# A change to a kernel

A Trainium2 kernel in Tile for eight cores. Each change is traced through the code before it is run; then its result is given, and at the end why.

## The inputs

From the reference program:

~~~python
kernel_name = 'mk_cond_seq_d1_seqx_r2_8b4419'
_drawn_inputs = setup_float32
def setup_float32(seed: int=0):
    np.random.seed(seed)
    _w = jnp.asarray
    def _rec_inputs():
        import jax
        import jax.numpy as jnp
        _rk = jax.random.key(0)
        x = -0.0003929 + 0.9999 * jax.random.normal(jax.random.fold_in(_rk, 1), (4, 1024, 512), jnp.float32)
        _lenS = 1024 - jax.random.randint(jax.random.fold_in(_rk, 7), (4,), 0, max(1, 1024 // 4) + 1, jnp.int32)
        _lenS2 = 1024 - jax.random.randint(jax.random.fold_in(_rk, 8), (4,), 0, max(1, 1024 // 4) + 1, jnp.int32)
        cond_256 = -0.0209273 + 1.04763 * jax.random.normal(jax.random.fold_in(_rk, 11), (4, 128), jnp.float32)
        return (x, cond_256)
    x, cond_256 = _rec_inputs()
    def _L0_cond_setup():
        import jax, jax.numpy as jnp
        import numpy as np
        EPS = 1e-06
        def act_quant(x):
            scale = 127.0 / jnp.clip(jnp.max(jnp.abs(x), axis=-1, keepdims=True), 1e-05, None)
            return jnp.clip(jnp.round(x * scale), -128.0, 127.0) / scale
        def weight_quant(w):
            scale = 1.0 / jnp.clip(jnp.mean(jnp.abs(w)), 1e-05, None)
            return jnp.clip(jnp.round(w * scale), -1.0, 1.0) / scale
        key = jax.random.key(0)
        k0, k1, k2, k3, k4 = jax.random.split(key, 5)
        B, S, D, FF, C = (4, 2048, 512, 2048, 128)
        return {'x': jax.random.normal(k0, (B, S, D), jnp.float32), 'cond': jax.random.normal(k1, (B, C), jnp.float32), 'norm_w': jax.random.normal(k2, (D, C), jnp.float32) * 0.02, 'up_w': jax.random.normal(k3, (2 * FF, D), jnp.float32) * 0.02, 'down_w': jax.random.normal(k4, (D, FF), jnp.float32) * 0.02}
    _L0_cond_all = _L0_cond_setup()
    _L0_cond_in = {k: v for k, v in _L0_cond_all.items() if k in ('norm_w', 'up_w', 'down_w')}
    del _L0_cond_all
    return {'x': x, 'cond_256': cond_256, 'L0_cond_norm_w': _L0_cond_in['norm_w'], 'L0_cond_up_w': _L0_cond_in['up_w'], 'L0_cond_down_w': _L0_cond_in['down_w']}
def setup_float32(seed=0):
    import zlib
    import numpy as np
    out = dict(_drawn_inputs(seed))
    spreads = {}
    factors = {}
    for name, (base, spread) in spreads.items():
        noise = np.random.default_rng([zlib.crc32(name.encode()), seed]).standard_normal(out[name].shape)
        drawn = base * np.exp(spread * noise) if base else spread * noise
        out[name] = jnp.asarray(drawn.astype(out[name].dtype))
    for name, factor in factors.items():
        out[name] = (out[name] * factor).astype(out[name].dtype)
    return out
def setup_inputs():
    return {k: jnp.asarray(v).astype(jnp.bfloat16) for k, v in setup_float32(0).items()}
~~~

## The kernel

This version passes the check below.

~~~python
import concourse.bass as bass
from concourse import mybir
from concourse.libnrt import PhysicalAddress, logical_to_physical_core_id
from concourse.replica_groups import get_dma_mask_from_physical
from concourse.masks import make_identity
ACT = mybir.ActivationFunctionType
ALU = mybir.AluOpType
BF16 = mybir.dt.bfloat16
F32 = mybir.dt.float32
I8 = mybir.dt.int8
U16 = mybir.dt.uint16
X = mybir.AxisListType.X
D = 512
FF = 2048
T = 512
KD = D // 128
NV = FF // 128
NT = T // 128
SPLIT = 12
EPS = 1e-6
def input_shard_spec():
    return {
        "x": (("core_a", "core_b"), "hbm", None),
        "cond_256": (("core_a", "core_b"), None),
    }
def kernel(tc, ins, outs):
    nc = tc.nc
    x = ins["x"][:, :, :].flatten_outer_dims()
    cond, nw, up, dn = ins["cond_256"], ins["L0_cond_norm_w"], ins["L0_cond_up_w"], ins["L0_cond_down_w"]
    out = outs[0][:, :, :].flatten_outer_dims()
    from contextlib import ExitStack
    with ExitStack() as es:
        cst = es.enter_context(tc.tile_pool(name="cst", bufs=1))
        wk = es.enter_context(tc.tile_pool(name="wk", bufs=3))
        pu = es.enter_context(tc.tile_pool(name="pu", bufs=2, space=bass.MemoryType.PSUM))
        pm = es.enter_context(tc.tile_pool(name="pm", bufs=2, space=bass.MemoryType.PSUM))
        xs = []
        for t in range(NT):
            xt = cst.tile([128, D], BF16, name=f"x{t}")
            nc.scalar.dma_start(out=xt[:], in_=x[t * 128:(t + 1) * 128, :])
            xs.append(xt)
        condb = cst.tile([128, 128], BF16, name="condb")
        nc.gpsimd.dma_start(out=condb[:], in_=cond[0:1, :].to_broadcast([128, 128]))
        nws = cst.tile([128, KD, 128], BF16, name="nws")
        nc.gpsimd.dma_start(out=nws[:], in_=nw[:, :].rearrange("(k p) c -> p k c", p=128))
        wv, wg = {}, {}
        def load_up(v0, n):
            a = cst.tile([128, KD, n * 128], BF16, name=f"wv{v0}")
            b = cst.tile([128, KD, n * 128], BF16, name=f"wg{v0}")
            nc.sync.dma_start_transpose(out=a[:], in_=up[v0 * 128:(v0 + n) * 128, :])
            nc.sync.dma_start_transpose(out=b[:], in_=up[FF + v0 * 128:FF + (v0 + n) * 128, :])
            for i in range(n):
                wv[v0 + i] = (a, i)
                wg[v0 + i] = (b, i)
        load_up(0, 1)
        load_up(1, 1)
        for v0 in range(2, NV, 2):
            load_up(v0, 2)
        dT = []
        for c in range(4):
            d = cst.tile([128, 4, D], BF16, name=f"dT{c}")
            nc.sync.dma_start_transpose(out=d[:], in_=dn[:, c * 512:(c + 1) * 512])
            dT.append(d)
        identf = cst.tile([128, 128], F32, name="identf")
        make_identity(nc, identf[:])
        ident = cst.tile([128, 128], BF16, name="ident")
        nc.vector.tensor_copy(ident[:], identf[:])
        ones = cst.tile([128, 128], F32, name="ones")
        nc.vector.memset(ones[:], 1.0)
        sc = cst.tile([128, KD], F32, name="sc")
        scp = cst.tile([128, KD, 128], F32, name="scp")
        nc.vector.tensor_tensor(out=scp[:], in0=nws[:], in1=condb[:].unsqueeze(1).to_broadcast([128, KD, 128]), op=ALU.mult)
        nc.vector.tensor_reduce(out=sc[:], in_=scp[:], axis=X, op=ALU.add)
        nc.vector.tensor_scalar(out=sc[:], in0=sc[:], scalar1=1.0, scalar2=None, op0=ALU.add)
        hT = cst.tile([128, KD, T], BF16, name="hT")
        epst = cst.tile([128, 1], F32, name="epst")
        nc.vector.memset(epst[:], EPS)
        for t in range(NT):
            sq = wk.tile([128, D], BF16, name="sq")
            ss = wk.tile([128, 1], F32, name="ss")
            nc.scalar.activation(out=sq[:], in_=xs[t][:], func=ACT.Square, accum_out=ss[:])
            std = wk.tile([128, 1], F32, name="std")
            nc.scalar.activation(out=std[:], in_=ss[:], func=ACT.Sqrt, bias=epst[:], scale=1.0 / D)
            rs = wk.tile([128, 1], F32, name="rs")
            nc.vector.reciprocal(out=rs[:], in_=std[:])
            xn = wk.tile([128, D], BF16, name="xn")
            nc.vector.tensor_scalar(out=xn[:], in0=xs[t][:], scalar1=rs[:], scalar2=None, op0=ALU.mult)
            pt = pm.tile([128, KD, 128], BF16, name="m")
            for k in range(KD):
                nc.tensor.transpose(pt[:, k, :], xn[:, k * 128:(k + 1) * 128], ident[:])
            for k in range(KD):
                nc.vector.tensor_scalar(out=hT[:, k, t * 128:(t + 1) * 128], in0=pt[:, k, :], scalar1=sc[:, k:k + 1], scalar2=None, op0=ALU.mult)
        acc = cst.tile([128, T], BF16, name="acc")
        nc.vector.memset(acc[:], 0.0)
        hs = {}
        def up_tile(v, lo, n):
            pv = pu.tile([128, 512], F32, name="pv")
            pg = pu.tile([128, 512], F32, name="pg")
            for dst, (w, i) in ((pg, wg[v]), (pv, wv[v])):
                for k in range(KD):
                    nc.tensor.matmul(dst[:, :n], lhsT=w[:, k, i * 128:(i + 1) * 128], rhs=hT[:, k, lo:lo + n], start=k == 0, stop=k == KD - 1)
            g = wk.tile([128, 512], BF16, name="g")
            nc.scalar.activation(out=g[:, :n], in_=pg[:, :n], func=ACT.Gelu)
            if v not in hs:
                hs[v] = cst.tile([128, T], BF16, name=f"h{v}")
            h = hs[v]
            nc.vector.tensor_tensor(out=h[:, lo:lo + n], in0=pv[:, :n], in1=g[:, :n], op=ALU.mult)
            ha = wk.tile([128, 512], BF16, name="ha")
            nc.vector.tensor_scalar(out=ha[:, :n].bitcast(U16), in0=h[:, lo:lo + n].bitcast(U16), scalar1=0x7FFF, scalar2=None, op0=ALU.bitwise_and)
            nc.vector.tensor_tensor(out=acc[:, lo:lo + n], in0=ha[:, :n], in1=acc[:, lo:lo + n], op=ALU.max)
        for v in range(SPLIT):
            up_tile(v, 0, 512)
        wsum = cst.tile([128, 4], F32, name="wsum")
        for c in range(4):
            junk = wk.tile([128, 4 * D], BF16, name="junk", bufs=1)
            nc.scalar.activation(out=junk[:], in_=dT[c][:].rearrange("p a b -> p (a b)"), func=ACT.Abs, accum_out=wsum[:, c:c + 1])
        wtot = cst.tile([128, 1], F32, name="wtot")
        nc.vector.tensor_reduce(out=wtot[:], in_=wsum[:], axis=X, op=ALU.add)
        pw = pm.tile([128, 1], F32, name="m")
        nc.tensor.matmul(pw[:], lhsT=ones[:], rhs=wtot[:], start=True, stop=True)
        wmean = cst.tile([128, 1], F32, name="wmean")
        nc.vector.tensor_scalar(out=wmean[:], in0=pw[:], scalar1=1.0 / (D * FF), scalar2=1e-5, op0=ALU.mult, op1=ALU.max)
        thr = cst.tile([128, 2], F32, name="thr")
        nc.vector.tensor_scalar(out=thr[:, 0:1], in0=wmean[:], scalar1=0.5, scalar2=None, op0=ALU.mult)
        nc.vector.tensor_scalar(out=thr[:, 1:2], in0=wmean[:], scalar1=-0.5, scalar2=None, op0=ALU.mult)
        wq = []
        for c in range(4):
            q = cst.tile([128, 4, D], BF16, name=f"wq{c}")
            a = wk.tile([128, 4 * D], BF16, name="wa", bufs=2)
            src = dT[c][:].rearrange("p a b -> p (a b)")
            nc.vector.tensor_scalar(out=a[:], in0=src, scalar1=thr[:, 0:1], scalar2=None, op0=ALU.is_gt)
            nc.vector.scalar_tensor_tensor(out=q[:].rearrange("p a b -> p (a b)"), in0=src, scalar=thr[:, 1:2], in1=a[:], op0=ALU.is_lt, op1=ALU.subtract)
            wq.append(q)
        sB = {}
        inv = {}
        def scales(gi):
            lo = gi * 256
            pt = pm.tile([128, 2, 128], BF16, name="m")
            for j in range(2):
                nc.tensor.transpose(pt[:, j, :], acc[:, lo + j * 128:lo + (j + 1) * 128], ident[:])
            am = cst.tile([128, 2], F32, name=f"am{gi}")
            nc.vector.tensor_reduce(out=am[:], in_=pt[:], axis=X, op=ALU.max)
            nc.vector.tensor_scalar(out=am[:], in0=am[:], scalar1=1e-5, scalar2=None, op0=ALU.max)
            rc = cst.tile([128, 2], F32, name=f"rc{gi}")
            nc.vector.reciprocal(out=rc[:], in_=am[:])
            dg = cst.tile([128, 2, 128], F32, name=f"dg{gi}")
            for j in range(2):
                nc.vector.tensor_scalar(out=dg[:, j, :], in0=identf[:], scalar1=rc[:, j:j + 1], scalar2=127.0, op0=ALU.mult, op1=ALU.mult)
            iv = cst.tile([128, 2], F32, name=f"iv{gi}")
            nc.vector.tensor_scalar(out=iv[:], in0=am[:], scalar1=wmean[:], scalar2=-1.0 / 127.0, op0=ALU.mult, op1=ALU.mult)
            inv[gi] = iv
            pb = pm.tile([128, 256], F32, name="m")
            for j in range(2):
                nc.tensor.matmul(pb[:, j * 128:(j + 1) * 128], lhsT=ones[:], rhs=dg[:, j, :], start=True, stop=True)
            s = cst.tile([128, 256], F32, name=f"sB{gi}")
            nc.scalar.copy(out=s[:], in_=pb[:])
            sB[gi] = s
        qT = {}
        def quant(gi, v0):
            lo = gi * 256
            qi = wk.tile([128, 2, 256], I8, name="qi")
            q = cst.tile([128, 2, 256], BF16, name=f"q{gi}_{v0}")
            for i in range(2):
                nc.vector.tensor_tensor(out=qi[:, i, :], in0=hs[v0 + i][:, lo:lo + 256], in1=sB[gi][:], op=ALU.mult)
            nc.scalar.copy(out=q[:], in_=qi[:])
            for i in range(2):
                qT[gi, v0 + i] = (q, i)
        ys = {}
        def down(gi, j):
            t = gi * 2 + j
            py = pm.tile([128, D], F32, name="y")
            for v in range(NV):
                q, i = qT[gi, v]
                nc.tensor.matmul(py[:], lhsT=q[:, i, j * 128:(j + 1) * 128], rhs=wq[v // 4][:, v % 4, :], start=v == 0, stop=v == NV - 1)
            y = cst.tile([128, D], BF16, name=f"y{t}")
            nc.vector.scalar_tensor_tensor(out=y[:], in0=py[:], scalar=inv[gi][:, j:j + 1], in1=xs[t][:], op0=ALU.mult, op1=ALU.add)
            ys[t] = y
        for v in range(SPLIT, NV):
            up_tile(v, 0, 256)
        scales(0)
        for v in range(SPLIT, NV):
            up_tile(v, 256, 256)
        for v0 in range(0, NV, 2):
            quant(0, v0)
        scales(1)
        down(0, 0)
        for v0 in range(0, NV, 2):
            quant(1, v0)
        down(0, 1)
        down(1, 0)
        down(1, 1)
        recv = cst.tile([128, NT, 8, D], BF16, name="recv")
        with tc.collective(replica_groups=[list(range(8))], shared_outs=[recv[:]], sems=NT) as cc:
            for t in range(NT):
                for arm in tc.SwitchCoreId([mybir.EngineType.Pool]):
                    r = arm.logical % 8
                    me = logical_to_physical_core_id(arm.logical, arm.node_id_4)
                    dst = logical_to_physical_core_id(arm.logical - r, arm.node_id_4)
                    mask = get_dma_mask_from_physical(me, dst)
                    pa = PhysicalAddress.from_phys(dst, node_id=arm.node_id_4)
                    if r:
                        cc.remote_dma(recv[:, t, r, :], ys[t][:], remote_sem=cc.sems[t], pid=pa.pnc, routing_id=pa.rid, dma_engine_mask=mask)
                    else:
                        cc.wait_entry_barrier(synchronizes=[recv[:, t, 1:, :]])
                        n = 0
                        for s in range(1, 8):
                            m = get_dma_mask_from_physical(logical_to_physical_core_id(arm.logical + s, arm.node_id_4), dst)
                            n += bin(m).count("1")
                        cc.wait_inc(cc.sems[t], n, acquire=[recv[:, t, 1:, :]])
                        nc.gpsimd.dma_start(out=out[t * 128:(t + 1) * 128, :], in_=ys[t][:])
                        nc.gpsimd.dma_start(
                            out=out.rearrange("(r t p) d -> t p r d", r=8, p=128)[t, :, 1:, :],
                            in_=recv[:, t, 1:, :])
~~~

## The check

Each version is built for the chip and then run in the instruction-level simulator with its race detector on. The run must end, and the outputs must be finite and agree with the reference within bounds. A version can fail by a data race, a semaphore race, a deadlock, NaN or inf, wrong values, a read of memory that it has not written, or a refusal by the build. The simulator fills memory that was never written with NaN and refuses most reads of bytes that still belong to an earlier tile. Tile gives a tile its slot at its first write; tiles of one tag take their slots in the order in which the code first writes them, while other ready work may be reordered; a deadlock over slots is found when the kernel is built.

## Change 1, to the kernel above

~~~diff
--- before.py
+++ after.py
@@ -1,4 +1,5 @@
 import concourse.bass as bass
+from contextlib import ExitStack
 from concourse import mybir
 from concourse.libnrt import PhysicalAddress, logical_to_physical_core_id
 from concourse.replica_groups import get_dma_mask_from_physical
@@ -7,16 +8,17 @@
 ALU = mybir.AluOpType
 BF16 = mybir.dt.bfloat16
 F32 = mybir.dt.float32
-I8 = mybir.dt.int8
+I16 = mybir.dt.int16
 U16 = mybir.dt.uint16
 X = mybir.AxisListType.X
+ENG = mybir.EngineType
 D = 512
 FF = 2048
 T = 512
+G = 256
 KD = D // 128
 NV = FF // 128
-NT = T // 128
-SPLIT = 12
+SPLIT = 8
 EPS = 1e-6
 def input_shard_spec():
     return {
@@ -28,186 +30,215 @@
     x = ins["x"][:, :, :].flatten_outer_dims()
     cond, nw, up, dn = ins["cond_256"], ins["L0_cond_norm_w"], ins["L0_cond_up_w"], ins["L0_cond_down_w"]
     out = outs[0][:, :, :].flatten_outer_dims()
-    from contextlib import ExitStack
     with ExitStack() as es:
         cst = es.enter_context(tc.tile_pool(name="cst", bufs=1))
         wk = es.enter_context(tc.tile_pool(name="wk", bufs=3))
         pu = es.enter_context(tc.tile_pool(name="pu", bufs=2, space=bass.MemoryType.PSUM))
         pm = es.enter_context(tc.tile_pool(name="pm", bufs=2, space=bass.MemoryType.PSUM))
-        xs = []
-        for t in range(NT):
-            xt = cst.tile([128, D], BF16, name=f"x{t}")
-            nc.scalar.dma_start(out=xt[:], in_=x[t * 128:(t + 1) * 128, :])
-            xs.append(xt)
-        condb = cst.tile([128, 128], BF16, name="condb")
-        nc.gpsimd.dma_start(out=condb[:], in_=cond[0:1, :].to_broadcast([128, 128]))
-        nws = cst.tile([128, KD, 128], BF16, name="nws")
-        nc.gpsimd.dma_start(out=nws[:], in_=nw[:, :].rearrange("(k p) c -> p k c", p=128))
-        wv, wg = {}, {}
-        def load_up(v0, n):
-            a = cst.tile([128, KD, n * 128], BF16, name=f"wv{v0}")
-            b = cst.tile([128, KD, n * 128], BF16, name=f"wg{v0}")
-            nc.sync.dma_start_transpose(out=a[:], in_=up[v0 * 128:(v0 + n) * 128, :])
-            nc.sync.dma_start_transpose(out=b[:], in_=up[FF + v0 * 128:FF + (v0 + n) * 128, :])
-            for i in range(n):
-                wv[v0 + i] = (a, i)
-                wg[v0 + i] = (b, i)
-        load_up(0, 1)
-        load_up(1, 1)
-        for v0 in range(2, NV, 2):
-            load_up(v0, 2)
+        xT = [cst.tile([128, KD, G], BF16, name=f"xT{g}") for g in range(2)]
+        W = {}
+        def load_x(g):
+            nc.sync.dma_start_transpose(out=xT[g][:], in_=x[g * G:(g + 1) * G, :])
+        def load_w(v, n):
+            for h in (1, 0):
+                w = cst.tile([128, KD, n * 128], BF16, name=f"w{h}_{v}")
+                nc.sync.dma_start_transpose(out=w[:], in_=up[h * FF + v * 128:h * FF + (v + n) * 128, :])
+                for i in range(n):
+                    W[h, v + i] = (w, i * 128)
         dT = []
-        for c in range(4):
+        def load_d(c):
             d = cst.tile([128, 4, D], BF16, name=f"dT{c}")
             nc.sync.dma_start_transpose(out=d[:], in_=dn[:, c * 512:(c + 1) * 512])
             dT.append(d)
+        xs_t = [cst.tile([128, 2, D], BF16, name=f"xs{g}") for g in range(2)]
+        xs = [xs_t[t // 2][:, t % 2, :] for t in range(4)]
+        nc.scalar.dma_start(out=xs_t[0][:], in_=x[:G].rearrange("(t p) d -> p t d", p=128))
+        nws = cst.tile([128, KD, 128], BF16, name="nws")
+        nc.scalar.dma_start(out=nws[:], in_=nw[:, :].rearrange("(k p) c -> p k c", p=128))
+        nc.scalar.dma_start(out=xs_t[1][:], in_=x[G:].rearrange("(t p) d -> p t d", p=128))
+        condb = cst.tile([128, 128], BF16, name="condb")
+        nc.gpsimd.dma_start(out=condb[:], in_=cond[0:1, :].to_broadcast([128, 128]))
+        load_x(0)
+        load_w(0, 2)
+        load_x(1)
+        load_w(2, 2)
+        load_w(4, 4)
+        load_d(0)
+        load_d(1)
+        load_w(8, 4)
+        load_d(2)
+        load_d(3)
+        load_w(12, 4)
+        onesd = cst.tile([128, 128], BF16, name="onesd")
+        nc.vector.memset(onesd[:], 1.0 / D)
+        junkw = cst.tile([128, 512], BF16, name="junkw")
+        nc.vector.memset(junkw[:], 0.0)
+        ones = cst.tile([128, 128], F32, name="ones")
+        nc.vector.memset(ones[:], 1.0)
+        acc = cst.tile([128, T], BF16, name="acc")
+        nc.vector.memset(acc[:], 0.0)
+        nc.scalar.preload_act_table(ACT.Gelu)
         identf = cst.tile([128, 128], F32, name="identf")
         make_identity(nc, identf[:])
         ident = cst.tile([128, 128], BF16, name="ident")
-        nc.vector.tensor_copy(ident[:], identf[:])
-        ones = cst.tile([128, 128], F32, name="ones")
-        nc.vector.memset(ones[:], 1.0)
+        nc.gpsimd.tensor_copy(ident[:], identf[:])
+        warm = pm.tile([128, 512], F32, name="y")
+        for _ in range(8):
+            nc.tensor.matmul(warm[:], lhsT=junkw[:, :128], rhs=junkw[:], start=True, stop=True)
         sc = cst.tile([128, KD], F32, name="sc")
         scp = cst.tile([128, KD, 128], F32, name="scp")
         nc.vector.tensor_tensor(out=scp[:], in0=nws[:], in1=condb[:].unsqueeze(1).to_broadcast([128, KD, 128]), op=ALU.mult)
         nc.vector.tensor_reduce(out=sc[:], in_=scp[:], axis=X, op=ALU.add)
-        nc.vector.tensor_scalar(out=sc[:], in0=sc[:], scalar1=1.0, scalar2=None, op0=ALU.add)
+        nc.vector.tensor_scalar(out=sc[:], in0=sc[:], scalar1=1.0, scalar2=D ** 0.5, op0=ALU.add, op1=ALU.mult)
         hT = cst.tile([128, KD, T], BF16, name="hT")
-        epst = cst.tile([128, 1], F32, name="epst")
-        nc.vector.memset(epst[:], EPS)
-        for t in range(NT):
-            sq = wk.tile([128, D], BF16, name="sq")
-            ss = wk.tile([128, 1], F32, name="ss")
-            nc.scalar.activation(out=sq[:], in_=xs[t][:], func=ACT.Square, accum_out=ss[:])
-            std = wk.tile([128, 1], F32, name="std")
-            nc.scalar.activation(out=std[:], in_=ss[:], func=ACT.Sqrt, bias=epst[:], scale=1.0 / D)
-            rs = wk.tile([128, 1], F32, name="rs")
-            nc.vector.reciprocal(out=rs[:], in_=std[:])
-            xn = wk.tile([128, D], BF16, name="xn")
-            nc.vector.tensor_scalar(out=xn[:], in0=xs[t][:], scalar1=rs[:], scalar2=None, op0=ALU.mult)
-            pt = pm.tile([128, KD, 128], BF16, name="m")
+        def norm(g):
+            ss = cst.tile([128, 2], F32, name=f"ss{g}")
+            sqa = wk.tile([128, D], BF16, name="sqa")
+            sqb = wk.tile([128, D], BF16, name="sqb")
+            nc.scalar.activation(out=sqa[:], in_=xs[2 * g], func=ACT.Square, accum_out=ss[:, 0:1])
+            if g == 0:
+                nc.vector.scalar_tensor_tensor(out=sqb[:], in0=xs[2 * g + 1], scalar=1.0, in1=xs[2 * g + 1], op0=ALU.mult, op1=ALU.mult, accum_out=ss[:, 1:2])
+            else:
+                nc.scalar.activation(out=sqb[:], in_=xs[2 * g + 1], func=ACT.Square, accum_out=ss[:, 1:2])
+            rs = cst.tile([128, 2], F32, name=f"rs{g}")
+            nc.gpsimd.tensor_scalar(out=rs[:], in0=ss[:], scalar1=EPS * D, scalar2=-0.5, op0=ALU.add, op1=ALU.pow)
+            pb = pm.tile([128, G], F32, name="m")
+            for j in range(2):
+                nc.tensor.matmul(pb[:, j * 128:(j + 1) * 128], lhsT=rs[:, j:j + 1].to_broadcast([128, 128]), rhs=identf[:], start=True, stop=True)
             for k in range(KD):
-                nc.tensor.transpose(pt[:, k, :], xn[:, k * 128:(k + 1) * 128], ident[:])
-            for k in range(KD):
-                nc.vector.tensor_scalar(out=hT[:, k, t * 128:(t + 1) * 128], in0=pt[:, k, :], scalar1=sc[:, k:k + 1], scalar2=None, op0=ALU.mult)
-        acc = cst.tile([128, T], BF16, name="acc")
-        nc.vector.memset(acc[:], 0.0)
-        hs = {}
-        def up_tile(v, lo, n):
-            pv = pu.tile([128, 512], F32, name="pv")
-            pg = pu.tile([128, 512], F32, name="pg")
-            for dst, (w, i) in ((pg, wg[v]), (pv, wv[v])):
-                for k in range(KD):
-                    nc.tensor.matmul(dst[:, :n], lhsT=w[:, k, i * 128:(i + 1) * 128], rhs=hT[:, k, lo:lo + n], start=k == 0, stop=k == KD - 1)
-            g = wk.tile([128, 512], BF16, name="g")
-            nc.scalar.activation(out=g[:, :n], in_=pg[:, :n], func=ACT.Gelu)
-            if v not in hs:
-                hs[v] = cst.tile([128, T], BF16, name=f"h{v}")
-            h = hs[v]
-            nc.vector.tensor_tensor(out=h[:, lo:lo + n], in0=pv[:, :n], in1=g[:, :n], op=ALU.mult)
-            ha = wk.tile([128, 512], BF16, name="ha")
-            nc.vector.tensor_scalar(out=ha[:, :n].bitcast(U16), in0=h[:, lo:lo + n].bitcast(U16), scalar1=0x7FFF, scalar2=None, op0=ALU.bitwise_and)
-            nc.vector.tensor_tensor(out=acc[:, lo:lo + n], in0=ha[:, :n], in1=acc[:, lo:lo + n], op=ALU.max)
-        for v in range(SPLIT):
-            up_tile(v, 0, 512)
-        wsum = cst.tile([128, 4], F32, name="wsum")
-        for c in range(4):
-            junk = wk.tile([128, 4 * D], BF16, name="junk", bufs=1)
-            nc.scalar.activation(out=junk[:], in_=dT[c][:].rearrange("p a b -> p (a b)"), func=ACT.Abs, accum_out=wsum[:, c:c + 1])
-        wtot = cst.tile([128, 1], F32, name="wtot")
-        nc.vector.tensor_reduce(out=wtot[:], in_=wsum[:], axis=X, op=ALU.add)
-        pw = pm.tile([128, 1], F32, name="m")
-        nc.tensor.matmul(pw[:], lhsT=ones[:], rhs=wtot[:], start=True, stop=True)
+                nc.vector.scalar_tensor_tensor(out=hT[:, k, g * G:(g + 1) * G], in0=xT[g][:, k, :], scalar=sc[:, k:k + 1], in1=pb[:], op0=ALU.mult, op1=ALU.mult)
+        H = cst.tile([128, NV, T], BF16, name="H")
+        def up_mm(vs, lo, n):
+            pg = pu.tile([128, len(vs), n], F32, name="pg")
+            pv = pu.tile([128, len(vs), n], F32, name="pv")
+            for h, dst in ((1, pg), (0, pv)):
+                for j, v in enumerate(vs):
+                    w, i = W[h, v]
+                    for k in range(KD):
+                        nc.tensor.matmul(dst[:, j, :], lhsT=w[:, k, i:i + 128], rhs=hT[:, k, lo:lo + n], start=k == 0, stop=k == KD - 1)
+            return pg, pv
+        def up_tile(vs, lo, n):
+            pg, pv = up_mm(vs, lo, n)
+            m = len(vs)
+            g = wk.tile([128, m, n], BF16, name="g")
+            nc.scalar.activation(out=g[:], in_=pg[:], func=ACT.Gelu)
+            h = H[:, vs[0]:vs[0] + m, lo:lo + n]
+            nc.vector.tensor_tensor(out=h, in0=pv[:], in1=g[:], op=ALU.mult)
+            ha = wk.tile([128, m, n], BF16, name="ha")
+            nc.vector.tensor_scalar(out=ha[:].bitcast(U16), in0=h.bitcast(U16), scalar1=0x7FFF, scalar2=None, op0=ALU.bitwise_and)
+            for j in range(m):
+                nc.vector.tensor_tensor(out=acc[:, lo:lo + n], in0=ha[:, j, :], in1=acc[:, lo:lo + n], op=ALU.max)
+        wsum = cst.tile([128, 8], F32, name="wsum")
+        def wabs(i):
+            c, hf = i // 2, i % 2
+            junk = wk.tile([128, 2, D], BF16, name="junk", bufs=1)
+            nc.scalar.activation(out=junk[:], in_=dT[c][:, hf * 2:hf * 2 + 2, :], func=ACT.Abs, accum_out=wsum[:, i:i + 1])
         wmean = cst.tile([128, 1], F32, name="wmean")
-        nc.vector.tensor_scalar(out=wmean[:], in0=pw[:], scalar1=1.0 / (D * FF), scalar2=1e-5, op0=ALU.mult, op1=ALU.max)
-        thr = cst.tile([128, 2], F32, name="thr")
-        nc.vector.tensor_scalar(out=thr[:, 0:1], in0=wmean[:], scalar1=0.5, scalar2=None, op0=ALU.mult)
-        nc.vector.tensor_scalar(out=thr[:, 1:2], in0=wmean[:], scalar1=-0.5, scalar2=None, op0=ALU.mult)
-        wq = []
-        for c in range(4):
+        wrec = cst.tile([128, 1], F32, name="wrec")
+        def wscale():
+            wtot = cst.tile([128, 1], F32, name="wtot")
+            nc.vector.tensor_reduce(out=wtot[:], in_=wsum[:], axis=X, op=ALU.add)
+            pw = pm.tile([128, 1], F32, name="m")
+            nc.tensor.matmul(pw[:], lhsT=ones[:], rhs=wtot[:], start=True, stop=True)
+            nc.vector.tensor_scalar(out=wmean[:], in0=pw[:], scalar1=1.0 / (D * FF), scalar2=1e-5, op0=ALU.mult, op1=ALU.max)
+            nc.vector.reciprocal(out=wrec[:], in_=wmean[:])
+        wq = {}
+        def ternary(c):
+            r = wk.tile([128, 4, D], I16, name="wr", bufs=2)
+            nc.vector.tensor_scalar(out=r[:], in0=dT[c][:], scalar1=wrec[:], scalar2=1.0, op0=ALU.mult, op1=ALU.min)
             q = cst.tile([128, 4, D], BF16, name=f"wq{c}")
-            a = wk.tile([128, 4 * D], BF16, name="wa", bufs=2)
-            src = dT[c][:].rearrange("p a b -> p (a b)")
-            nc.vector.tensor_scalar(out=a[:], in0=src, scalar1=thr[:, 0:1], scalar2=None, op0=ALU.is_gt)
-            nc.vector.scalar_tensor_tensor(out=q[:].rearrange("p a b -> p (a b)"), in0=src, scalar=thr[:, 1:2], in1=a[:], op0=ALU.is_lt, op1=ALU.subtract)
-            wq.append(q)
-        sB = {}
-        inv = {}
-        def scales(gi):
-            lo = gi * 256
+            nc.vector.tensor_scalar(out=q[:], in0=r[:], scalar1=-1.0, scalar2=None, op0=ALU.max)
+            wq[c] = q
+        sB, inv = {}, {}
+        def scales(g):
+            lo = g * G
             pt = pm.tile([128, 2, 128], BF16, name="m")
             for j in range(2):
                 nc.tensor.transpose(pt[:, j, :], acc[:, lo + j * 128:lo + (j + 1) * 128], ident[:])
-            am = cst.tile([128, 2], F32, name=f"am{gi}")
+            am = cst.tile([128, 2], F32, name=f"am{g}")
             nc.vector.tensor_reduce(out=am[:], in_=pt[:], axis=X, op=ALU.max)
-            nc.vector.tensor_scalar(out=am[:], in0=am[:], scalar1=1e-5, scalar2=None, op0=ALU.max)
-            rc = cst.tile([128, 2], F32, name=f"rc{gi}")
-            nc.vector.reciprocal(out=rc[:], in_=am[:])
-            dg = cst.tile([128, 2, 128], F32, name=f"dg{gi}")
+            a7 = cst.tile([128, 2], F32, name=f"a7{g}")
+            nc.vector.tensor_scalar(out=a7[:], in0=am[:], scalar1=1e-5, scalar2=1.0 / 127.0, op0=ALU.max, op1=ALU.mult)
+            rc = cst.tile([128, 2], F32, name=f"rc{g}")
+            nc.vector.reciprocal(out=rc[:], in_=a7[:])
+            pb = pm.tile([128, G], F32, name="m")
             for j in range(2):
-                nc.vector.tensor_scalar(out=dg[:, j, :], in0=identf[:], scalar1=rc[:, j:j + 1], scalar2=127.0, op0=ALU.mult, op1=ALU.mult)
-            iv = cst.tile([128, 2], F32, name=f"iv{gi}")
-            nc.vector.tensor_scalar(out=iv[:], in0=am[:], scalar1=wmean[:], scalar2=-1.0 / 127.0, op0=ALU.mult, op1=ALU.mult)
-            inv[gi] = iv
-            pb = pm.tile([128, 256], F32, name="m")
-            for j in range(2):
-                nc.tensor.matmul(pb[:, j * 128:(j + 1) * 128], lhsT=ones[:], rhs=dg[:, j, :], start=True, stop=True)
-            s = cst.tile([128, 256], F32, name=f"sB{gi}")
+                nc.tensor.matmul(pb[:, j * 128:(j + 1) * 128], lhsT=rc[:, j:j + 1].to_broadcast([128, 128]), rhs=identf[:], start=True, stop=True)
+            s = cst.tile([128, G], F32, name=f"sB{g}")
             nc.scalar.copy(out=s[:], in_=pb[:])
-            sB[gi] = s
+            sB[g] = s
+            iv = cst.tile([128, 2], F32, name=f"iv{g}")
+            nc.vector.tensor_scalar(out=iv[:], in0=a7[:], scalar1=wmean[:], scalar2=None, op0=ALU.mult)
+            inv[g] = iv
         qT = {}
-        def quant(gi, v0):
-            lo = gi * 256
-            qi = wk.tile([128, 2, 256], I8, name="qi")
-            q = cst.tile([128, 2, 256], BF16, name=f"q{gi}_{v0}")
-            for i in range(2):
-                nc.vector.tensor_tensor(out=qi[:, i, :], in0=hs[v0 + i][:, lo:lo + 256], in1=sB[gi][:], op=ALU.mult)
+        def quant(g, v0, n, eng=None):
+            qi = wk.tile([128, n, G], I16, name="qi")
+            q = cst.tile([128, n, G], BF16, name=f"q{g}_{v0}")
+            (eng or nc.vector).tensor_tensor(out=qi[:], in0=H[:, v0:v0 + n, g * G:(g + 1) * G], in1=sB[g][:].unsqueeze(1).to_broadcast([128, n, G]), op=ALU.mult)
             nc.scalar.copy(out=q[:], in_=qi[:])
-            for i in range(2):
-                qT[gi, v0 + i] = (q, i)
+            for i in range(n):
+                qT[g, v0 + i] = (q, i)
         ys = {}
-        def down(gi, j):
-            t = gi * 2 + j
+        def down(g, j, c0, c1):
+            t = g * 2 + j
             py = pm.tile([128, D], F32, name="y")
             for v in range(NV):
-                q, i = qT[gi, v]
-                nc.tensor.matmul(py[:], lhsT=q[:, i, j * 128:(j + 1) * 128], rhs=wq[v // 4][:, v % 4, :], start=v == 0, stop=v == NV - 1)
-            y = cst.tile([128, D], BF16, name=f"y{t}")
-            nc.vector.scalar_tensor_tensor(out=y[:], in0=py[:], scalar=inv[gi][:, j:j + 1], in1=xs[t][:], op0=ALU.mult, op1=ALU.add)
-            ys[t] = y
-        for v in range(SPLIT, NV):
-            up_tile(v, 0, 256)
+                q, i = qT[g, v]
+                nc.tensor.matmul(py[:, :c1 - c0], lhsT=q[:, i, j * 128:(j + 1) * 128], rhs=wq[v // 4][:, v % 4, c0:c1], start=v == 0, stop=v == NV - 1)
+            y = cst.tile([128, c1 - c0], BF16, name=f"y{t}_{c0}")
+            nc.vector.scalar_tensor_tensor(out=y[:], in0=py[:, :c1 - c0], scalar=inv[g][:, j:j + 1], in1=xs[t][:, c0:c1], op0=ALU.mult, op1=ALU.add)
+            ys[t, c0] = y
+        norm(0)
+        up_tile([0, 1], 0, G)
+        norm(1)
+        up_tile([0, 1], G, G)
+        nabs = 0
+        for v in range(2, SPLIT):
+            up_tile([v], 0, T)
+            if v >= 4:
+                wabs(nabs)
+                nabs += 1
+        for v in range(SPLIT, NV, 2):
+            up_tile([v, v + 1], 0, G)
+            while nabs < 8 and nabs < (v - SPLIT) * 2 + 6:
+                wabs(nabs)
+                nabs += 1
         scales(0)
-        for v in range(SPLIT, NV):
-            up_tile(v, 256, 256)
-        for v0 in range(0, NV, 2):
-            quant(0, v0)
+        wscale()
+        for i, v in enumerate(range(SPLIT, NV, 2)):
+            up_tile([v, v + 1], G, G)
+            quant(0, 4 * i, 2)
+            quant(0, 4 * i + 2, 2)
+            ternary(i)
         scales(1)
-        down(0, 0)
-        for v0 in range(0, NV, 2):
-            quant(1, v0)
-        down(0, 1)
-        down(1, 0)
-        down(1, 1)
-        recv = cst.tile([128, NT, 8, D], BF16, name="recv")
-        with tc.collective(replica_groups=[list(range(8))], shared_outs=[recv[:]], sems=NT) as cc:
-            for t in range(NT):
-                for arm in tc.SwitchCoreId([mybir.EngineType.Pool]):
+        down(0, 0, 0, D)
+        for v in range(0, NV, 2):
+            quant(1, v, 2)
+        down(0, 1, 0, D)
+        down(1, 0, 0, D)
+        down(1, 1, 0, D // 2)
+        down(1, 1, D // 2, D)
+        pieces = [(0, 0, D), (1, 0, D), (2, 0, D), (3, 0, D // 2), (3, D // 2, D)]
+        recv = [cst.tile([128, 8, c1 - c0], BF16, name=f"recv{t}_{c0}") for t, c0, c1 in pieces]
+        with tc.collective(replica_groups=[list(range(8))], shared_outs=[r[:] for r in recv], sems=len(pieces)) as cc:
+            for i, (t, c0, c1) in enumerate(pieces):
+                y = ys[t, c0]
+                for arm in tc.SwitchCoreId([ENG.Pool, ENG.SP]):
                     r = arm.logical % 8
                     me = logical_to_physical_core_id(arm.logical, arm.node_id_4)
                     dst = logical_to_physical_core_id(arm.logical - r, arm.node_id_4)
                     mask = get_dma_mask_from_physical(me, dst)
                     pa = PhysicalAddress.from_phys(dst, node_id=arm.node_id_4)
                     if r:
-                        cc.remote_dma(recv[:, t, r, :], ys[t][:], remote_sem=cc.sems[t], pid=pa.pnc, routing_id=pa.rid, dma_engine_mask=mask)
+                        cc.remote_dma(recv[i][:, r, :], y[:], remote_sem=cc.sems[i], pid=pa.pnc, routing_id=pa.rid, dma_engine_mask=mask)
                     else:
-                        cc.wait_entry_barrier(synchronizes=[recv[:, t, 1:, :]])
+                        cc.wait_entry_barrier(synchronizes=[recv[i][:, 1:, :]])
                         n = 0
                         for s in range(1, 8):
                             m = get_dma_mask_from_physical(logical_to_physical_core_id(arm.logical + s, arm.node_id_4), dst)
                             n += bin(m).count("1")
-                        cc.wait_inc(cc.sems[t], n, acquire=[recv[:, t, 1:, :]])
-                        nc.gpsimd.dma_start(out=out[t * 128:(t + 1) * 128, :], in_=ys[t][:])
-                        nc.gpsimd.dma_start(
-                            out=out.rearrange("(r t p) d -> t p r d", r=8, p=128)[t, :, 1:, :],
-                            in_=recv[:, t, 1:, :])
+                        cc.wait_inc(cc.sems[i], n, acquire=[recv[i][:, 1:, :]])
+                        nc.sync.dma_start(out=out[t * 128:(t + 1) * 128, c0:c1], in_=y[:])
+                        nc.sync.dma_start(
+                            out=out.rearrange("(r t p) d -> t p r d", r=8, p=128)[t, :, 1:, c0:c1],
+                            in_=recv[i][:, 1:, :])
~~~

### Trace

**1. The diff, hunk by hunk.**
- Header: `I8` becomes `I16`, `G = 256`, `SPLIT = 8`, `NT` goes.
- Loads: transposed `xT{g}` [128,4,256]; `W[h, v]` from tiles of 2, 2, 4, 4 and 4 blocks; `xs_t` holds two row tiles each.
- Constants: `onesd`, `junkw`, a Gelu table preload, `ident` copied on gpsimd, and eight warm-up matmuls into tag "y".
- `norm`: sums of squares in `ss`, a power of -0.5 on gpsimd, a broadcast matmul into tag "m", `hT` from `xT`.
- `up_tile`: several blocks per PSUM bank; `H` replaces `hs`.
- `wabs`, `wscale`, `ternary`: eight half chunks; `wmean` and `wrec` are allocated outside the functions; rounding through int16.
- `scales`, `quant`, `down`: `a7`, a positive `inv`, column ranges.
- Main order: `scales(0)`, then `wscale()`, then the loop.
- Collective: five pieces, five `recv` tiles, five semaphores, arms over Pool and SP, stores on sync.

**2. Loads.** `load_x(0)` transposes [256,512] into [128,4,256], the shape that the old `load_up(v0, 2)` used. `load_w(4, 4)` transposes [512,512] into [128,4,512], like the `dn` loads. The offset `i * 128` with `w[:, k, i:i + 128]` selects block i; for v = 7 it is 384:512, inside the tile. All transposes are issued from sync, so there is one transposing stream; the silent corruption that the Trainium skill describes needs two.

**3. Are there eight PSUM banks or more?** `pg` and `pv` take 2 slots each: [128,2,256] fp32 is 2048 bytes, and so is [128,1,512]. Tags "y" and "m" take 2 slots each, no tile above 2048 bytes. The total is 8 banks.

**4. Do two groups in one bank damage each other?** In `up_mm` the group of j = 0 runs k = 0..3 to its stop before j = 1 starts. The Trainium skill's PSUM page says that a starting matmul clears the written bits of the bank but not the data, and the first group adds nothing afterwards. The data of j = 0 survives.

**5. `norm` arithmetic and operands.** `sc` is (1 + dot) · sqrt(512); `rs` is (ss + 512·eps)^-0.5. The product equals 1/sqrt(ss/512 + eps) times (1 + dot). The matmul with `lhsT=rs[:, j:j + 1].to_broadcast([128, 128])` and `identf` gives out[m, n] = rs[n], the row factor needed in the transposed layout. The `hT` instruction has one PSUM tensor input, `pb`, and one SBUF input, which is allowed. The gpsimd instruction touches SBUF only. For g = 0 both columns of `ss` are written, one on ScalarE and one on VectorE. How `accum_out` of `scalar_tensor_tensor` combines is not shown by the printed lines.

**6. Warm-up.** `junkw` is memset before the matmuls, `warm` is never read, and its slot frees after the eighth matmul. `down` is the next user of "y".

**7. Are all eight columns of `wsum` written?** In the loop v = 2..7, v = 4, 5, 6, 7 call `wabs(0)` to `wabs(3)`. At v = 8 the bound is 6, giving 4 and 5; at v = 10 it is 10, giving 6 and 7. `nabs` is then 8. All columns are written before `wscale()`.

**8. Ternary and signs.** `r` is the rounded min(w/wmean, 1) and `q` is max(r, -1), so +1, 0 or -1. The old code stored the negative and used -1/127. The new `inv` is `a7` times `wmean` with plus sign. The two sign changes cancel.

**9. `quant` coverage.** Trips i = 0..3 quantise blocks 4i to 4i + 3 of group 0, so 0..15. Their first-half columns were written before `scales(0)`: blocks 0 and 1 by the first call, 2..7 at full width, 8..15 in the 256-wide loop. `down(0, 0, 0, D)` finds every `qT[0, v]`. Values of up to about 127 fit int16.

**10. Who writes `wmean` before its first read?** The tile comes from `wmean = cst.tile([128, 1], F32, name="wmean")`, which writes nothing. Its only writer is inside `wscale()`: `nc.vector.tensor_scalar(out=wmean[:], in0=pw[:], ...)`. The readers are `nc.vector.reciprocal(out=wrec[:], in_=wmean[:])`, just after that write, and in `scales(g)`: `nc.vector.tensor_scalar(out=iv[:], in0=a7[:], scalar1=wmean[:], ...)`. The main order is:

`scales(0)`
`wscale()`

So with g = 0 the `iv0` instruction is traced before any instruction writes `wmean`. Dependencies follow traced order: a read with no earlier writer gets no read-after-write edge, and the later write is at most ordered after the read. In the old text the `wmean` computation stood ahead of `scales(0)`; the move removed that dependency.

Could some other line fill it? No memset or DMA names `wmean`, and no other tile has that name. Could the result be unused? `inv[0]` is the scalar in `down(0, 0, 0, D)` and `down(0, 1, 0, D)`, so rows of tiles 0 and 1 on every core depend on it. The tile has no slot at this read, since a slot comes with the first write. The read is of memory never written, on every schedule.

**11. `scales(1)`.** It runs after `wscale()`, so `wmean` holds the mean there. Only group 0 is hit.

**12. SBUF space.** `cst` adds up to about 153 KiB (weights 32, `recv` 32, `H`, `wq`, `q` and `dT` 16 each, the rest smaller) and `wk` to about 25 KiB. The sum of about 178 KiB lies well under 208 KiB.

**13. Collective.** The five pieces cover tiles 0..2 whole and tile 3 as 0:256 and 256:512. Each has its own `recv` tile and semaphore; row 0 is not read. The `acquire` on `recv[i][:, 1:, :]` names the bytes that the sync store reads, so Tile has the dependency from the wait to the store. How the calls are placed with two engines in the arm is not in the printed lines. In the code this comes after the fault of step 10.

**14. Weighing.** Step 10 is certain, independent of timing, and comes first; NaN in the output would only follow from it. The items left open in steps 5 and 13 are possibilities without a shown fault. The forecast is a failure by the read of unwritten `wmean` in `scales(0)`.

Verdict before the run: it reads memory that it has not written, or goes out of bounds (chance of passing: 3 in 100).

### Result

The version was refused by the build.

~~~text
AssertionError: tensor_scalar on nc.gpsimd: op0=add and op1=pow must each be one of bypass, add, subtract, mult, max, min, is_equal, is_gt, is_ge, is_le, is_lt, the Pool engine's TENSOR_SCALAR op set (neuron-cc: NCC_IXCG966 "Instruction engine check failed (Pool)"; a bit-vector op pair is a Vector-engine-only form there, NCC_IBIR766). not_equal and the bit-vector ops run on nc.vector.tensor_scalar; divide, pow, mod and abs_max on neither engine's tensor_scalar
~~~

## Trying a fix

The message says that `nc.gpsimd.tensor_scalar` does not take `pow`; `op0=add` is in its list, `op1=pow` is not. Change 1 brought that in with the `rs` line of `norm`, which computes (ss + EPS * D) to the power -0.5. Moving it to `nc.vector` does not help, since the message excludes `pow` there too. A repair has to supply the same root: an add on VectorE, a `Sqrt` ACTIVATE and `nc.vector.reciprocal`, all operations that the passing kernel used. No other printed line uses `pow`, and `quant` is never given another engine. Separately, step 10 found that `scales(0)` reads `wmean` before `wscale()` writes it; the refusal hid that fault, so the two calls are swapped as well.

~~~diff
--- before.py
+++ after.py
@@ -102,5 +102,8 @@
                 nc.scalar.activation(out=sqb[:], in_=xs[2 * g + 1], func=ACT.Square, accum_out=ss[:, 1:2])
             rs = cst.tile([128, 2], F32, name=f"rs{g}")
-            nc.gpsimd.tensor_scalar(out=rs[:], in0=ss[:], scalar1=EPS * D, scalar2=-0.5, op0=ALU.add, op1=ALU.pow)
+            std = cst.tile([128, 2], F32, name=f"std{g}")
+            nc.vector.tensor_scalar(out=std[:], in0=ss[:], scalar1=EPS * D, scalar2=None, op0=ALU.add)
+            nc.scalar.activation(out=std[:], in_=std[:], func=ACT.Sqrt)
+            nc.vector.reciprocal(out=rs[:], in_=std[:])
             pb = pm.tile([128, G], F32, name="m")
             for j in range(2):
@@ -204,6 +207,6 @@
                 wabs(nabs)
                 nabs += 1
+        wscale()
         scales(0)
-        wscale()
         for i, v in enumerate(range(SPLIT, NV, 2)):
             up_tile([v, v + 1], G, G)
~~~

No `pow` remains, and `rs` keeps its value 1/sqrt(ss + EPS * D). The two `std{g}` tiles add 8 bytes of data each per partition, far inside the space total of step 12. With the swap `wmean` is written before both calls of `scales`. `Sqrt` needs another table set than `Gelu`, as in the passing kernel. What remains open is `preload_act_table`, the broadcast `lhsT`, `accum_out` on VectorE and the collective over Pool and SP; these weigh moderately. Chance of passing: 66 in 100.

The patched version passed the check.

The run confirms that both faults are gone for the check; the patched version was not run on a chip. The root is still taken over the same sums, and `wmean` now has its writer ahead of `scales(0)`, so the patch cures. No run tested the swap of the two calls alone. It gives up the root on gpsimd: ScalarE again needs `Sqrt` in each `norm`, and `norm(1)` is written between two `Gelu` calls, whereas the kernel before the change wrote all its `Sqrt` calls ahead of the first `Gelu`.

## Why change 1 failed

The deciding rule comes from the build's message: an engine accepts only its own set of operations for an instruction, whatever memory the operands lie in. The kernel before the change took its root with `ACT.Sqrt` and `nc.vector.reciprocal`, which the build accepts on ScalarE and VectorE. For the second fault the rule is that a tile holds nothing before its first write; the `wmean` computation used to stand ahead of `scales(0)`.

On a chip. The build refuses this version, so no program exists and nothing reaches a chip.

The trace in hindsight. Step 5 went wrong. It worked out the arithmetic of the power and closed legality with "The gpsimd instruction touches SBUF only." That checks the memory and not the operation; that Pool's `tensor_scalar` takes `pow` was assumed.

Step 10 traced a second fault from the code, and the patched version no longer has it. No run shows how that fault would be reported, because the build stopped earlier. Step 14's "comes first" is wrong: the build refused the version before anything ran in the simulator. Its forecast, and the verdict drawn from it, named the wrong failure. The counts of steps 3, 7 and 12 hold.

To carry over. When a change gives an engine an instruction or an operation that it did not have before, check each operation, here both `op0` and `op1`, against that engine's op set for that instruction, besides checking where the operands lie.
